# A change to a kernel

A Trainium2 kernel in raw Bass. Each change is traced through the code before it is run; then its result is given, and at the end why.

## The inputs

From the reference program:

~~~python
kernel_name = 'mk_gnn_preln_d2_gnn_r32_9a9099'
~~~

The reference program's inputs, by name, type and shape:

~~~text
x: float32 [50000, 128]
src: int32 [100000]
dst: int32 [100000]
edge_attr_64: float32 [1650000, 64]
L0_gnn_Wl1: float32 [128, 128]
L0_gnn_bl1: float32 [128]
L0_gnn_Wr1: float32 [128, 128]
L0_gnn_Wlh: float32 [2, 128, 128]
L0_gnn_blh: float32 [2, 128]
L0_gnn_Wrh: float32 [2, 128, 128]
L1_gnn_W: float32 [128, 128]
L1_gnn_att_src: float32 [128]
L1_gnn_att_dst: float32 [128]
L1_gnn_bias: float32 [128]
L1_gnn_We: float32 [64, 128]
L1_gnn_be: float32 [128]
~~~

## The kernel

This version passes the check below. Parts that the changes do not touch are left out, as marked.

~~~python
import concourse.bass as bass
from concourse import mybir
from contextlib import ExitStack
F32 = mybir.dt.float32
BF16 = mybir.dt.bfloat16
I32 = mybir.dt.int32
ALU = mybir.AluOpType
ACT = mybir.ActivationFunctionType
AX = mybir.AxisListType
P = 128
N = 50000
E = 100000
D = 128
TILE = 2 * P
NG = -(-N // TILE)
NPAD = NG * TILE
TAIL = N - (NG - 1) * TILE
BEYOND = 1 << 20
NW = 3
SG = 4
NSG = NG // SG
# ... lines 22 to 28 left out
RUN = 5 * P
# ... lines 30 to 37 left out
HALF = NG // 2
UNROLL = 12
WRING = UNROLL // SG * SW
MRING = 2 * SW
RING = 4
DEEP = 12
GRING = UNROLL // SG
NRING = 6
OWN = 7
NT = -(-N // P)
NE = -(-E // P)
TAIL_T = N - (NT - 1) * P
NAT_P, NAT = 125, 800
CW = 132
FAR = float(1 << 18)
NOWHERE = -1000.0
# ... lines 54 to 60 stand in the diff
        if i is not None and off < 0:
            i, off = i - 1, off + UNROLL
        self.i, self.off = i, off
        self.t = off if i is None else UNROLL * i + off
        self.b = off % 2
        self.r = off % RING
# ... lines 67 to 70 left out
        self.there = i is not None or 0 <= off < NG
# ... lines 72 to 76 left out
        self.win = [(own + n) % WRING for n in range(NW)]
        self.mw = [(own + n) % MRING for n in range(NW)]
        self.new = range(0 if self.m == 0 else 1, NW)
        self.parts = range(0 if self.k == 0 else 1, NW)
    def at(self, d):
        return Step(self.i, self.off + d)
    def uses(self, ring):
        return self.off // ring if self.i is None else (UNROLL // ring) * self.i + self.off // ring
def steps(eng, late, body):
    for t in range(NG + late):
        body(Step(None, t))
# ... lines 88 to 102 left out
def wait(eng, sem, value):
    if not isinstance(value, int) or value > 0:
        eng.wait_ge(sem, value)
# ... lines 106 to 110 left out
    def inc(self, instruction, by=1):
# ... lines 112 to 115 left out
    def at(self, n):
        return self.i * self.per + (self.base + n)
# ... lines 118 to 120 left out
def build(nc, x, src, dst, wl1, bl1, wr1, wlh, blh, wrh, w_gat, att_s, att_d, bias, out):
    ctx = ExitStack()
    with ctx:
        def sb(name, shape, dt=F32):
            return ctx.enter_context(nc.sbuf_tensor(name, shape, dt))
        def sem(name):
            return ctx.enter_context(nc.semaphore(name))
        tab = [nc.dram_tensor(f"tab{i}", [NPAD, D], F32).ap() for i in range(2)]
        turned = [nc.dram_tensor(f"turned{i}", [NG * P, TILE], F32).ap() for i in range(2)]
        inv_d = nc.dram_tensor("inv_d", [NG, TILE], F32).ap()
# ... lines 131 to 134 left out
        tab_c = nc.dram_tensor("tab_c", [NPAD, CW], F32).ap()
        x1_d = nc.dram_tensor("x1_d", [NPAD, D], F32).ap()
        ident = sb("ident", [P, P])
# ... lines 138 to 142 left out
        part = sb("part", [P, 2])
        thr = sb("thr", [P, 2])
        eps = sb("eps", [P, 1])
        w_raw = sb("w_raw", [P, 7, P])
        wcat = sb("wcat", [P, LAYERS, 2 * D])
        w_t = sb("w_t", [P, P])
        wg = sb("wg", [P, D + 2])
# ... lines 150 to 161 stand in the diff
        cmp_n = sb("cmp_n", [NAT_P, NAT])
        cmp_m = sb("cmp_m", [NAT_P, NAT])
        first = sb("first", [NAT_P, P])
# ... lines 165 to 177 left out
        in_tile = cut_w[0:HALF, 0:2 * RUN].rearrange("p (q e) -> p q e", q=2)
# ... lines 179 to 182 left out
        deg = sb("deg", [HALF, 2, TILE])
# ... lines 184 to 194 left out
        after = sb("after", [HALF, HWIN, P])
# ... lines 196 to 215 left out
        rows = sb("rows", [P, WRING, CW])
        sage = sb("sage", [P, 8960])
        x_g = sage[:, 0:7168].rearrange("p (r e) -> p r e", r=GR)
        own_t = sage[:, 0:1792].rearrange("p (v e) -> p v e", v=OWN)
        inv_b = sage[:, 1792:2816].rearrange("p (r e) -> p r e", r=RING)
# ... lines 221 to 226 stand in the diff
        h_c = sage[:, 5888:6400].rearrange("p (b j d) -> p b j d", b=2, j=2)
        h_t = sage[:, 6400:6912].rearrange("p (b e) -> p b e", b=2)
        g_c = sage[:, 6912:7968].rearrange("p (r j c) -> p r j c", r=RING, j=2)
        xin = sb("xin", [P, RING, 2, D])
# ... lines 231 to 236 stand in the diff
        own_c = own_w[:, :].rearrange("p (r j c) -> p r j c", r=DEEP, j=2)
        cut = cut_w[:, :].bitcast(BF16).rearrange("p (w n) -> p w n", w=WRING)
        prob = sage[:, 0:4608].rearrange("p (w n) -> p w n", w=MRING)
        node_of = sage[:, 4608:6144].bitcast(BF16).rearrange("p (r e) -> p r e", r=NRING)
        x1c = sage[:, 6144:7680].rearrange("p (r j d) -> p r j d", r=NRING, j=2)
        res = sage[:, 7680:8704].rearrange("p (r j d) -> p r j d", r=RING, j=2)
        part_o = sage[:, 8704:8960].rearrange("p (j d) -> p j d", j=2)
# ... lines 244 to 278 left out
        g_h = spare[:, 1556:1684]
        g_t = spare[:, 1684:1940]
        g_st = sb("g_st", [P, 6])
# ... lines 282 to 292 stand in the diff
        def pair(bk, w=D, stride=D):
            return bk[:, 0:2 * stride].rearrange("p (j w) -> p j w", j=2)[:, :, 0:w]
# ... lines 295 to 311 stand in the diff
            eng.wait_ge(row_ld[g.q], 16 * ((ph - 1) * gathered(g.q, NG) + gathered(g.q, g.t + 1)))
        def own_there(eng, g, ph):
            if ph == 1:
                eng.wait_ge(S["oc_a"], g.t + 1)
            else:
                eng.wait_ge(S[f"ol{g.v}"], 16 * ((ph - 2) * (NG // OWN) + g.uses(OWN) + 1))
        block = ctx.enter_context(nc.Block())
        def pair_rows(a, t):
# ... lines 320 to 325 stand in the diff
            eng.dma_start(d_nat[:, :], dst.rearrange("(p a) -> p a", a=NAT)).then_inc(S["nat_ld"], 16)
            eng.wait_ge(S["const_v"], 1)
            eng.dma_start(d_nxt[0:NAT_P - 1, :],
# ... lines 329 to 337 left out
            for a, to in zip((src, dst), edges):
                eng.dma_start(to[0:E].rearrange("(p a) -> p a", a=NAT), a.rearrange("(p a) -> p a", a=NAT)
                              ).then_inc(S["edge_st"], 16)
            for to in edges:
                eng.dma_start(to[E:EP].rearrange("(p a) -> p a", p=2), pad[:, :]).then_inc(S["edge_st"], 16)
# ... lines 343 to 357 left out
            for n, b in enumerate([bl1, blh[0, :], blh[1, :], bias]):
                eng.dma_start(b_bc[:, n, :], b.partition_broadcast(P)).then_inc(wt, 16)
# ... lines 360 to 363 left out
            for g in range(NSG):
                eng.wait_ge(S["h_a"], g + 1)
# ... lines 366 to 376 left out
            with eng.Else():
                general_sync(eng)
        def fast_sync(eng):
# ... lines 380 to 389 stand in the diff
                for v in range(OWN):
# ... lines 391 to 402 stand in the diff
                            wait(eng, S["ot_done"], g.t - RING + 1)
# ... lines 404 to 426 stand in the diff
                eng.wait_ge(S[f"stx{b}"], 16 * (NG // 2))
            def phase_c(s):
                for g in ahead(s, 4):
                    if g.there:
                        wait(eng, S["res_v"], g.t - DEEP + 1)
                        eng.dma_start(own_c[:, g.q, :, :], node_rows(tab_c, g.t)).then_inc(S[f"cl{g.q}"], 16)
# ... lines 433 to 439 stand in the diff
                    if o.last:
                        eng.dma_start(out[N - TAIL:N, :], res[0:TAIL, o.r, 0, :]).then_inc(S[f"out{o.r}"], 16)
                    else:
                        eng.dma_start(node_rows(out, o.t), res[:, o.r, :, :]).then_inc(S[f"out{o.r}"], 16)
            steps(eng, 8, phase_c)
            for r in range(RING):
                eng.wait_ge(S[f"out{r}"], 16 * NG // RING)
        def gpsimd_program(eng):
            g = S["const_g"]
            eng.memset(ident[:, :], 0.0).then_inc(g, 1)
# ... lines 450 to 454 left out
            eng.memset(shift_m[:, :, :], 0.0).then_inc(S["shift_g"], 1)
            eng.wait_ge(S["shift_g"], 1)
            for k in range(1, GROUP_ROWS):
                eng.affine_select(out=shift_m[:, k - 1, :], in_=shift_m[:, k - 1, :], compare_op=ALU.not_equal,
                                  fill=1.0, base=k, pattern=[[-1, HALF]], channel_multiplier=1).then_inc(S["shift_g"], 1)
            eng.memset(rows[:, :, :], 0.0).then_inc(S["zrow"], 1)
            eng.memset(low[:, :], 0.0).then_inc(S["low_g"], 1)
            eng.memset(g_row[:, :], 0.0).then_inc(S["low_g"], 1)
            eng.memset(g_dst[:, :], 0.0).then_inc(S["low_g"], 1)
            eng.memset(g_sum[:, :], 0.0).then_inc(S["low_g"], 1)
            eng.memset(g_new[:, :], 0.0).then_inc(S["low_g"], 1)
            eng.memset(g_node[:, :], 0.0).then_inc(S["low_g"], 1)
            eng.memset(g_x[:, :], 0.0).then_inc(S["low_g"], 1)
            eng.memset(g_init[:, :, :], 0.0).then_inc(S["low_g"], 1)
            eng.wait_ge(S["low_g"], 8)
            eng.affine_select(out=low[:, :], in_=low[:, :], compare_op=ALU.is_ge, fill=1.0,
                              base=0, pattern=[[1, P]], channel_multiplier=-1).then_inc(S["low_g"], 1)
            eng.memset(g_init[:, 1, D + 1:D + 2], -BIG).then_inc(S["low_g"], 1)
            eng.memset(g_node[:, D:D + 1], 1.0).then_inc(S["low_g"], 1)
# ... lines 474 to 493 left out
            to = [head[:, k, :] for k in range(4)] + [tail[:, 0, :], tail[:, 1, :], head[:, 4, :]]
# ... lines 495 to 504 left out
        def fast_gpsimd(eng):
            eng.wait_ge(S["zrow"], 1)
            eng.wait_ge(S["idx_g"], 1)
            for ph in range(1, LAYERS + 2):
                ka = (ph - 1) * NG
# ... lines 510 to 533 left out
        def scalar_program(eng):
            def weights():
                for n in range(7):
                    eng.wait_ge(S["wt_ps"], n + 1)
                    to = wcat[:, n // 2, (n % 2) * D:(n % 2 + 1) * D] if n < 6 else w_t[:, :]
                    eng.activation(to, bank[n][:, 0:P], ACT.Copy).then_inc(S["wt_cp"], 1)
                eng.activation(wg[:, 0:D], w_raw[:, 6, :], ACT.Copy).then_inc(S["wt_cp"], 1)
                eng.wait_ge(S["wt_ps"], 8)
                eng.activation(wg[:, D:D + 2], bank[0][:, 0:2], ACT.Copy).then_inc(S["wg_cp"], 1)
            for g in range(NSG + 1):
                if g == GAHEAD:
                    weights()
                if g < NSG:
                    eng.wait_ge(S["ln_v"], g + 1)
                    eng.activation(std[:, g % 2, :], mv[:, g % 2, :, 1], ACT.Sqrt, bias=eps[:, 0:1]
                                   ).then_inc(S["ln_a"], 1)
                o = g - 1
                if o >= 0:
                    eng.wait_ge(S["nmr_v"], o + 1)
# ... lines 553 to 555 left out
                    a.then_inc(S["h_a"], 1)
# ... lines 557 to 562 left out
        def fast_scalar(eng):
            def norm_scale(g, k):
                eng.wait_ge(S["ln_v"], k + 1)
                eng.activation(std[:, g.b, 0:2], mv[:, g.b, 0:2, 1], ACT.Sqrt, bias=eps[:, 0:1]
                               ).then_inc(S["ln_a"], 1)
            def norm(g, k, to, tile, at):
                eng.wait_ge(S["nmr_v"], k + 1)
                for j in range(2):
# ... lines 571 to 582 stand in the diff
                    for o in ahead(s, 2):
                        if ph == 1 and o.there:
                            eng.wait_ge(S["ot_done"], o.t + 1)
                            wait(eng, S["dense_done"], o.t - OWN + 1)
                            eng.activation(own_t[:, o.v, :].rearrange("p (n j) -> p j n", j=2),
                                           pair(ps_own[o.b], D, D), ACT.Copy).then_inc(S["oc_a"], 1)
                    o = s.at(-4)
# ... lines 590 to 606 stand in the diff
                eng.wait_ge(S[f"sq{v}"], 16 * (LAYERS - 1) * (NG // OWN))
# ... lines 608 to 641 stand in the diff
                    rows_there(eng, s, LAYERS + 1)
                    wait(eng, S["zm_done"], s.t - SG - 2)
                    for w in s.new:
                        a, b = columns(s, w)
                        m = eng.activation(score[:, s.mw[w], a:b], cut[:, s.win[w], a:b], ACT.Identity,
                                           bias=rows[:, s.win[w], D:D + 1])
                    m.then_inc(S["sc_a"], 1)
                o = s.at(-1)
                if o.there:
                    eng.wait_ge(S["mx_v"], o.t + 1)
                    wait(eng, S["br_done"], o.uses(SG) - 1)
                    eng.activation(node_of[:, o.n, :], ps_z[o.t % 3][:, :], ACT.Identity, scale=1.0 / CUT,
                                   bias=ones[:, 0:1]).then_inc(S["mt_a"], 1)
                    if s.k == 0:
                        eng.wait_ge(S["fs_v"], 10 * o.uses(SG) + 5)
                        eng.activation(pself[:, :], dself[:, :], ACT.Exp).then_inc(S["pf_a"], 1)
                o = s.at(-7)
                if o.there:
                    eng.wait_ge(S["hs_v"], 4 * o.uses(SG) + 4)
# ... lines 661 to 669 left out
        def tensor_program(eng):
            eng.wait_ge(S["const_g"], 4)
            eng.wait_ge(S["prep_ld"], 1)
            eng.transpose(bank[7][:, 0:NAT_P], first[:, :], ident[0:NAT_P, 0:NAT_P]).then_inc(S["first_ps"], 1)
# ... lines 674 to 696 left out
        def fast_tensor(eng):
            eng.wait_ge(S["wg_cp"], 1)
            eng.wait_ge(S["idx_g"], 2)
            def sums(s, ph):
                eng.wait_ge(S["mask_done"], (ph - 1) * NG + s.t + 1)
                wait(eng, S["sum_v"], kept(ph, s.t, len(ps_agg[ph])))
                rows_there(eng, s, ph)
                to = ps_agg[ph][s.t % len(ps_agg[ph])]
                for w, a, b in ((1, 0, TILE), (0, 0, P), (2, P, TILE)):
                    c = a if w == 1 else P - a
                    m = eng.matmul(to[:, a:b], rows[:, s.win[w], 0:D], mask[:, s.mw[w], c:c + b - a],
                                   start=(w == 1), stop=(w == 2))
                m.then_inc(S["agg_done"], 1)
            for ph in range(1, LAYERS):
                ka = (ph - 1) * NG
                def phase(s):
                    for o in ahead(s, 3):
                        if ph == 1 and o.there:
                            eng.wait_ge(S[f"x_ld{o.r}"], 16 * (o.uses(RING) + 1))
                            wait(eng, S["oc_a"], o.t - 1)
                            for j in range(2):
                                m = eng.transpose(ps_own[o.b][:, j * P:(j + 1) * P], xin[:, o.r, j, :], ident[:, :])
                            m.then_inc(S["ot_done"], 1)
# ... lines 720 to 722 left out
                    if o.there:
                        own_there(eng, o, ph)
                        eng.wait_ge(S["t_v"], ka + o.t + 1)
                        wait(eng, S["z_a"], kept(ph, o.t, len(ps_zz[ph])))
                        to = ps_zz[ph][o.t % len(ps_zz[ph])][:, 0:TILE]
                        eng.matmul(to, wcat[:, ph - 1, D:2 * D], own_t[:, o.v, :], start=True, stop=False)
                        eng.matmul(to, wcat[:, ph - 1, 0:D], agg_t[:, o.r, :], start=False, stop=True
                                   ).then_inc(S["dense_done"], 1)
                    o = s.at(-7)
# ... lines 732 to 778 stand in the diff
                    for j in range(2):
# ... lines 780 to 788 stand in the diff
                if s.there:
                    eng.wait_ge(S["sc_a"], s.t + 1)
                    wait(eng, S["mt_a"], s.t - 2)
                    for j in range(2):
                        for n in range(2):
                            m = eng.transpose(ps_z[s.t % 3][:, j * TILE + n * P:j * TILE + (n + 1) * P],
                                              score[:, s.mw[j + n], (1 - n) * P:(2 - n) * P], ident[:, :])
# ... lines 796 to 807 left out
                if o.there and s.k == 0:
                    eng.wait_ge(S["mt_a"], o.t + 1)
                    eng.wait_ge(S["fs_v"], 10 * o.uses(SG) + 10)
                    wait(eng, S["hs_v"], 4 * o.uses(SG))
# ... lines 812 to 820 left out
            steps(eng, 8, phase_c)
        def vector_program(eng):
            eng.memset(pad[:, :], BEYOND)
            eng.memset(d_nxt[:, :], N).then_inc(S["const_v"], 1)
# ... lines 825 to 831 stand in the diff
                seq[0] += 1
                ins.then_inc(S["prep_seq"], 1)
                eng.wait_ge(S["prep_seq"], seq[0])
            op(eng.tensor_copy(part[:, :], part_i[:, :]))
            op(eng.tensor_scalar(thr[:, 0:1], part[:, 0:1], 2.0 * TILE, None, ALU.mult))
            op(eng.tensor_scalar(thr[:, 1:2], part[:, 0:1], 2.0 * TILE, float(TILE), ALU.mult, ALU.add))
            eng.wait_ge(S["nat_ld"], 16)
            op(eng.tensor_scalar(first[:, :], ones[0:NAT_P, :], d_nat[:, 0:1], None, ALU.mult))
            eng.sem_inc(S["prep_ld"], 1)
# ... lines 841 to 859 left out
            eng.sem_inc(S["prep_v"], 1)
            def stats_g(g):
                eng.wait_ge(S[f"xg{g % GR}"], 16 * (g // GR + 1))
                wait(eng, S["ln_v"], g)
# ... lines 864 to 918 left out
            eng.sem_inc(S["chain_v"], 1)
# ... lines 920 to 926 left out
            for k in (2, 1):
                to = came[:, 0:1] if k > 1 else lead[:, 0:1]
# ... lines 929 to 1002 left out
        def fast_vector(eng, op, close_up):
            eng.wait_ge(S["low_g"], 11)
            def stats(g, k, tile, at):
                wait(eng, S["ln_v"], k)
# ... lines 1007 to 1009 left out
            def stats_end(g, k):
                eng.wait_ge(S["bn_v"], k + 1)
                if g.i is not None:
                    eng.sem_inc(S["turn_v"], 1)
                for j in range(2):
                    m = eng.bn_aggr(mv[:, g.b, j, :], bst[:, j, :])
                m.then_inc(S["ln_v"], 1)
            def scale(g, k):
                eng.wait_ge(S["ln_a"], k + 1)
                wait(eng, S["h_a"], k - 1)
                eng.reciprocal(rstd[:, g.b, 0:2], std[:, g.b, 0:2]).then_inc(S["rs_v"], 1)
            def shift(g, k):
                eng.wait_ge(S["rs_v"], k + 1)
                eng.scalar_tensor_tensor(nmr[:, g.b, 0:2], mv[:, g.b, 0:2, 0], -1.0, rstd[:, g.b, 0:2], ALU.mult,
                                         ALU.mult).then_inc(S["nmr_v"], 1)
            op(eng.tensor_tensor(in_tile[:, :, :], in_tile[:, :, :], valid[:, :, :], ALU.subtract))
            op(eng.tensor_tensor(w_a[:, :, :], iota[0:HALF, :].unsqueeze(1).to_broadcast([HALF, 2, RUN]),
                                 drel[:, :, :], ALU.subtract))
            op(eng.tensor_tensor(ends[:, :, :], w_a[:, :, :], in_tile[:, :, :], ALU.mult))
            for b in range(MOVES_S):
                close_up(ends, b)
# ... lines 1031 to 1037 stand in the diff
                    return
                a, b = columns(g, w)
                node = dcol[:, bass.ds(g.w + w, 1)]
                if value is None:
                    m = eng.tensor_scalar(to[:, g.mw[w], a:b], io[:, a:b], node, None, ALU.is_equal)
                else:
                    m = eng.tensor_scalar(to[:, g.win[w], a:b], io[:, a:b], node, value, ALU.not_equal, ALU.mult)
                if w == NW - 1:
                    m.then_inc(S[done], 1)
            def mask_part(g, ph, w):
                if g.there:
                    if w == 0:
                        wait(eng, S["agg_done"], kept(ph, g.t, 8))
                    masks(g, mask, iota, "mask_done", w, None)
            def with_own(o, ph):
                ka = (ph - 1) * NG
                eng.wait_ge(S["agg_done"], ka + o.t + 1)
                own_there(eng, o, ph)
                wait(eng, S["dense_done"], kept(ph, o.t, RING))
                ps = ps_agg[ph][o.t % len(ps_agg[ph])]
                eng.tensor_tensor(agg_t[:, o.r, :], ps[:, 0:TILE], own_t[:, o.v, :], ALU.add).then_inc(S["sum_v"], 1)
            def mean(o, ph):
                eng.wait_ge(S["sum_v"], (ph - 1) * NG + o.t + 1)
                eng.wait_ge(S[f"il{o.r}"], 16 * ((ph - 1) * (NG // RING) + o.uses(RING) + 1))
                eng.tensor_tensor(agg_t[:, o.r, :], agg_t[:, o.r, :], inv_b[:, o.r, :], ALU.mult
# ... lines 1063 to 1068 stand in the diff
                    if s.t == 0:
                        for g in (s, s.at(1), s.at(2)):
                            for w in range(NW):
                                mask_part(g, ph, w)
                    if o.there:
                        with_own(o, ph)
                    mask_part(s.at(3), ph, 0)
                    mask_part(s.at(3), ph, 1)
                    mask_part(s.at(3), ph, 2)
                    if o.there:
                        mean(o, ph)
                    f = s.at(-5)
# ... lines 1081 to 1099 stand in the diff
                eng.wait_ge(S[f"sq{v}"], 16 * (LAYERS - 1) * (NG // OWN))
# ... lines 1101 to 1133 stand in the diff
                    eng.tensor_tensor(x1b[:, b.b, :, :], x1[:, b.r, :, :],
# ... lines 1135 to 1141 stand in the diff
                        if w == 0:
                            wait(eng, S["pr_a"], g.t - DEEP + 1)
                        masks(g, cut, iota_b, "cut_v", w, -CUT)
                if s.i is None and s.t == 0:
# ... lines 1146 to 1150 left out
                if front:
                    for n in range(SG):
                        f = s.at(n - SG)
                        eng.wait_ge(S[f"cl{f.q}"], 16 * (f.uses(DEEP) + 1))
# ... lines 1155 to 1158 left out
                    wait(eng, S["br_done"], o.uses(SG))
                    eng.wait_ge(S["mx_v"], o.t + 1)
                    eng.tensor_tensor(top[:, :], mx[:, :], oc[:, :, D], ALU.max).then_inc(fs, 1)
                    wait(eng, S["pf_a"], o.uses(SG))
# ... lines 1163 to 1259 left out
        def general_sync(eng):
            v_base = 0
            eng.wait_ge(S["low_g"], 11)
            for ph in range(LAYERS + 2):
                ld, st = Count(S[f"gn_ld{ph}"]), Count(S[f"gn_st{ph}"])
# ... lines 1265 to 1292 left out
                    eng.sem_inc(S["turn_s"], 1)
# ... lines 1294 to 1297 left out
        def general_gpsimd(eng):
            stored = {0: 32, 1: 32, 2: 32, 3: 48}
            v_base = 0
            for ph in range(LAYERS + 1):
                ld, rw, st = Count(S[f"ge_ld{ph}"]), Count(S[f"ge_rows{ph}"]), Count(S[f"ge_st{ph}"])
# ... lines 1303 to 1416 left out
        def general_vector(eng):
# ... lines 1418 to 1429 left out
            def sums(ph):
                kb = NE * (ph - 1)
                with eng.Fori(0, NE) as i:
                    ev.begin(8, i)
                    def o(ins):
                        ev.inc(ins)
                        eng.wait_ge(S["ge_v"], ev.now())
                    edge_ids(o, i, kb)
                    eng.wait_ge(S["ge_m"], i * 2 + (2 * kb + 1))
                    o(eng.tensor_scalar(same[:, :], bank[0][:, 0:P], df[:, 0:1], None, ALU.is_equal))
                    first_of(o)
                    eng.wait_ge(S["ge_m"], i * 2 + (2 * kb + 2))
                    eng.wait_ge(S[f"ge_rows{ph - 1}"], i * 32 + 32)
                    o(eng.tensor_tensor(g_new[:, 0:D + 1], g_sum[:, 0:D + 1], bank[1][:, 0:D + 1], ALU.add))
                ev.end(NE)
# ... lines 1445 to 1473 left out
            for ph in range(LAYERS + 2):
# ... lines 1475 to 1482 left out
                def body(t, n):
# ... lines 1484 to 1490 left out
                            eng.sem_inc(S["turn_v"], 1)
# ... lines 1492 to 1500 left out
                    elif ph <= LAYERS:
# ... lines 1502 to 1506 left out
                        to = g_node[:, 0:D] if ph < LAYERS else wide[:, :]
# ... lines 1508 to 1555 left out
~~~

## The check

Each version is built for the chip and then run in the instruction-level simulator with its race detector on. The run must end, and the outputs must be finite and agree with the reference within bounds. A version can fail by a data race, a semaphore race, a deadlock, NaN or inf, wrong values, a read of memory that it has not written, or a refusal by the build. The simulator fills memory that was never written with NaN and refuses most reads of bytes that still belong to an earlier tile. The race detector takes semaphore waits and drains, with what follows from them, as order. Queue order serves between TensorE's matmuls and transposes, except in the row-tile case below; on another engine it does not order a compute instruction's write after an earlier compute instruction's read, whatever the distance. It also counts as data races, when nothing orders them, two engines on one PSUM bank and 32-partition quadrant, reads included; two matmuls from different row tiles of one tiling mode into one bank and quadrant; and two Pool instructions in which different Q7 cores both read or both write the same 16 partitions, the cores being counted from each operand's start partition. A wait on an engine's compute instruction covers its earlier compute instructions. Most reads of SBUF or PSUM bytes last written under another tensor's name are refused, padding included.

## Change 1, to the kernel above

~~~diff
--- before.py
+++ after.py
@@ -54,7 +54,6 @@
 BIG = 2.0 ** 126
 CUT = 2.0 ** 100
 LAYERS = 3
-SP = 3
 EP = (E // (RUN + 1) + 2) * (RUN + 1)
 class Step:
     def __init__(self, i, off):
@@ -150,12 +149,6 @@
         att = sb("att", [P, 2])
         b_bc = sb("b_bc", [P, LAYERS + 1, D])
         b_col = sb("b_col", [P, LAYERS - 1])
-        ones_b = sb("ones_b", [P, P], BF16)
-        b_part = sb("b_part", [SP, SP, D], BF16)
-        b_rest = sb("b_rest", [SP, 2, D])
-        b_sum = sb("b_sum", [SP, D])
-        b_row = sb("b_row", [SP, 2, D], BF16)
-        is_part = sb("is_part", [SP, SP])
         d_nat = sb("d_nat", [NAT_P, NAT], I32)
         d_nxt = sb("d_nxt", [NAT_P, NAT], I32)
         s_nat = sb("s_nat", [NAT_P, NAT], I32)
@@ -221,6 +214,7 @@
         agg_t = sage[:, 2816:3840].rearrange("p (r e) -> p r e", r=RING)
         new_t = sage[:, 3840:5632].rearrange("p (v e) -> p v e", v=OWN)
         new_h = sage[:, 5632:6656].rearrange("p (r j d) -> p r j d", r=RING, j=2)
+        w_out = sage[:, 6656:8448].rearrange("p (v j d) -> p v j d", v=OWN, j=2)
         act = sage[:, 3840:4352].rearrange("p (b j d) -> p b j d", b=2, j=2)
         x1 = sage[:, 4352:5376].rearrange("p (r j d) -> p r j d", r=RING, j=2)
         x1b = sage[:, 5376:5888].rearrange("p (b j d) -> p b j d", b=2, j=2)
@@ -231,6 +225,9 @@
         mask = sb("mask", [P, MRING, TILE])
         bst = sb("bst", [P, GJ, 6])
         mv = sb("mv", [P, 2, GJ, 2])
+        t_b = sb("t_b", [P, 2, 2, D])
+        deg_n = sb("deg_n", [P, 4, HALF])
+        inv_n = sb("inv_n", [P, 4, HALF])
         std = sb("std", [P, 2, GJ])
         rstd = sb("rstd", [P, 2, GJ])
         nmr = sb("nmr", [P, 2, GJ])
@@ -282,11 +279,13 @@
         g_mv = sb("g_mv", [P, 2])
         g_out = spare[:, 1940:2068]
         bank = [ctx.enter_context(nc.psum_tensor(f"bank{i}", [P, 512], F32)) for i in range(8)]
-        ps_agg = [None, bank[0:2], bank[0:3], bank[0:2]]
-        ps_zz = [None, bank[3:5], bank[3:6], bank[3:5]]
+        ps_agg = [None, bank[0:2], bank[0:3]]
+        ps_zz = [None, bank[3:5], bank[3:6]]
         ps_own = [bank[2], bank[5]]
+        ps_deg = bank[2]
         ps_n = bank[6:8]
-        ps_g = [bank[2], bank[5]]
+        ps_y = bank[0:4]
+        ps_g = bank[4:6]
         ps_z = [bank[0], bank[1], bank[3]]
         ps_e = bank[2]
         ps_o = bank[4:8]
@@ -295,17 +294,19 @@
         names = ("const_g const_v prep_v prep_ld nat_ld src_ld nxt_ld wt_ld row_ld run_ld "
                  "wt_ps wt_cp first_ps idx_g ix_ps front_d net_v pk_st win_ld end_v deg_v inv_st "
                  "x_ld0 x_ld1 x_ld2 x_ld3 xg0 xg1 xg2 xg3 xg4 xg5 xg6 hg0 hg1 hg2 hg3 hg4 hg5 hg6 ol0 ol1 ol2 ol3 ol4 ol5 ol6 il0 il1 il2 il3 ot_done oc_a mask_done agg_done "
-                 "sum_v t_v l_v z_a n_cp sq0 sq1 sq2 sq3 sq4 sq5 sq6 b_v ln_v ln_a rs_v nmr_v h_a tr_done ht_cp dense_done wg_done g_cp st0 st1 st2 "
+                 "sum_v t_v l_v y_v w_v z_a dn_ps dn_v n_cp sq0 sq1 sq2 sq3 sq4 sq5 sq6 b_v ln_v ln_a rs_v nmr_v h_a tr_done ht_cp dense_done wg_done g_cp st0 st1 st2 "
                  "st3 x1_v x1b_v stx0 stx1 "
                  "one_v turn cl0 cl1 cl2 cl3 cl4 cl5 cl6 cl7 cl8 cl9 cl10 cl11 cx0 cx1 cx2 cx3 cx4 cx5 cut_v sc_a zm_done "
                  "mx_v mt_a fs_v pf_a br_done hs_v pr_a t1_v "
                  "pv_done res_v cd_v bn_v out0 out1 out2 out3 zrow flag_v flag_ps wg_cp flag_rdy "
-                 "ge_v ge_a ge_m gn_v gn_a "
-                 "gn_m low_g edge_st prep_seq turn_v turn_s chain_v chain_ps shift_g").split()
+                 "ge_v ge_a "
+                 "low_g edge_st prep_seq turn_v turn_s chain_v chain_ps shift_g").split()
         S = {n: sem(n) for n in names}
         general = [f"ge_{n}{k}" for k in range(LAYERS + 1) for n in ("ld", "rows", "st")]
         general += [f"gn_{n}{k}" for k in range(LAYERS + 2) for n in ("ld", "st")]
         main = [f"{n}{k}" for n, ring in (("ol", OWN), ("sq", OWN), ("il", RING), ("cl", RING)) for k in range(ring)]
+        general += ["ge_m", "gn_v", "gn_a", "gn_m"]
+        main += ["dn_v", "y_v", "w_v", "dn_ps"]
         S.update((n, S[of]) for n, of in zip(general, main, strict=True))
         row_ld = [sem(f"row_ld{q}") for q in range(DEEP)]
         def rows_there(eng, g, ph):
@@ -320,6 +321,9 @@
             return a[t * TILE:(t + 1) * TILE, :].rearrange("(p j) d -> p j d", j=2)
         def kept(ph, t, ring):
             return (ph - 1) * NG + max(t - ring + 1, 0)
+        def of_node(a, t):
+            u, q = t // 2, t % 2
+            return [a[:, 2 * q + j, u:u + 1] for j in range(2)]
         def node_rows(a, t):
             return a[bass.ds(t * TILE, TILE), :].rearrange("(j p) d -> p j d", j=2)
         def sync_program(eng):
@@ -380,10 +384,9 @@
             def load_x(s):
                 ld = S[f"x_ld{s.r}"]
                 if s.last:
-                    eng.dma_start(xin[0:TAIL // 2, s.r, :, :],
-                                  x[N - TAIL:N, :].rearrange("(p j) d -> p j d", j=2)).then_inc(ld, 16)
+                    eng.dma_start(xin[0:TAIL, s.r, 0, :], x[N - TAIL:N, :]).then_inc(ld, 16)
                 else:
-                    eng.dma_start(xin[:, s.r, :, :], pair_rows(x, s.t)).then_inc(ld, 16)
+                    eng.dma_start(xin[:, s.r, :, :], node_rows(x, s.t)).then_inc(ld, 16)
             for g in range(GR):
                 eng.wait_ge(S[f"hg{g}"], 16 * len(range(g, NSG, GR)))
             for ph in range(1, LAYERS + 1):
@@ -391,12 +394,16 @@
                     wait(eng, S[f"sq{v}"], 16 * (ph - 1) * (NG // OWN))
                 def load(g):
                     if ph > 1:
-                        wait(eng, S["dense_done"], kept(ph, g.t, OWN))
+                        wait(eng, S["dense_done" if ph < LAYERS else "agg_done"], kept(ph, g.t, OWN))
                         eng.dma_start(own_t[:, g.v, :], turned[(ph - 1) % 2][g.t * P:(g.t + 1) * P, :]
                                       ).then_inc(S[f"ol{g.v}"], 16)
-                    wait(eng, S["t_v"], kept(ph, g.t, RING))
-                    eng.dma_start(inv_b[:, g.r, :], inv_d[g.t, :].partition_broadcast(P)
-                                  ).then_inc(S[f"il{g.r}"], 16)
+                    if ph < LAYERS:
+                        wait(eng, S["t_v"], kept(ph, g.t, RING))
+                        eng.dma_start(inv_b[:, g.r, :], inv_d[g.t, :].partition_broadcast(P)
+                                      ).then_inc(S[f"il{g.r}"], 16)
+                    else:
+                        wait(eng, S["x1_v"], g.t - RING + 1)
+                        load_x(g)
                 def phase(s):
                     for g in ahead(s, 5):
                         if ph == 1 and g.there:
@@ -404,23 +411,19 @@
                             eng.dma_start(xin[:, g.r, :, :], pair_rows(tab[0], g.t)).then_inc(S[f"x_ld{g.r}"], 16)
                     if ph == 1 and s.t == 0:
                         eng.wait_ge(S["deg_v"], 1)
-                        eng.dma_start(inv_d[:, :].rearrange("(u q) e -> u (q e)", q=2),
-                                      deg[:, :, :].rearrange("u q e -> u (q e)")).then_inc(S["inv_st"], 16)
+                        eng.dma_start(inv_d[:, :].rearrange("(u q) e -> u q e", q=2), in_tile[:, :, 0:TILE]
+                                      ).then_inc(S["inv_st"], 16)
                         eng.wait_ge(S["inv_st"], 16)
                     for g in ahead(s, 2):
                         if g.there:
                             load(g)
-                    g = s.at(-2)
-                    if ph == LAYERS and g.there:
-                        wait(eng, S["x1_v"], g.t - RING + 1)
-                        load_x(g)
-                    o = s.at(-6)
+                    o = s.at(-4)
                     if ph == LAYERS and o.there:
                         eng.wait_ge(S["x1b_v"], o.t + 1)
                         eng.dma_start(pair_rows(x1_d, o.t), x1b[:, o.b, :, :]).then_inc(S[f"stx{o.b}"], 16)
                 if ph == LAYERS:
-                    eng.wait_ge(S["oc_a"], NG)
-                steps(eng, 6 if ph == LAYERS else 0, phase)
+                    eng.wait_ge(S["ot_done"], NG)
+                steps(eng, 4 if ph == LAYERS else 0, phase)
             for r in range(RING):
                 eng.wait_ge(S[f"st{r}"], 16 * (LAYERS * NG // RING))
             for b in range(2):
@@ -433,7 +436,7 @@
                 g = s.at(-3)
                 if g.there:
                     wait(eng, S["res_v"], g.t - NRING + 1)
-                    eng.dma_start(x1c[:, g.n, :, :], node_rows(x1_d, g.t)).then_inc(S[f"cx{g.n}"], 16)
+                    eng.dma_start(x1c[:, g.n, :, :], pair_rows(x1_d, g.t)).then_inc(S[f"cx{g.n}"], 16)
                 o = s.at(-8)
                 if o.there:
                     eng.wait_ge(S["res_v"], o.t + 1)
@@ -571,12 +574,18 @@
                     a = eng.activation(to[:, j, :], tile[:, at, j, :], ACT.Relu,
                                        bias=nmr[:, g.b, j:j + 1], scale=rstd[:, g.b, j:j + 1])
                 a.then_inc(S["h_a"], 1)
-            def store_t(o, ph, done):
-                eng.wait_ge(done, max(ph - 1, 0) * NG + o.t + 1)
-                eng.dma_start(turned[ph % 2][o.t * P:(o.t + 1) * P, :], new_t[:, o.v, :]).then_inc(S[f"sq{o.v}"], 16)
-            def store_h(o, ph, done):
-                eng.wait_ge(done, max(ph - 1, 0) * NG + o.t + 1)
-                eng.dma_start(pair_rows(tab[ph % 2], o.t), new_h[:, o.r, :, :]).then_inc(S[f"st{o.r}"], 16)
+            def store_t(o, ph):
+                if ph == 1:
+                    eng.wait_ge(S["l_v"], o.t + 1)
+                    of = new_t[:, o.v, :]
+                else:
+                    eng.wait_ge(S["w_v"], o.t + 1)
+                    of = w_out[:, o.v, :, :].rearrange("p j d -> p (j d)")
+                eng.dma_start(turned[ph % 2][o.t * P:(o.t + 1) * P, :], of).then_inc(S[f"sq{o.v}"], 16)
+            def store_h(o, ph):
+                eng.wait_ge(S["n_cp"], (ph - 1) * NG + o.t + 1)
+                to = pair_rows(tab[1], o.t) if ph == 1 else node_rows(tab[0], o.t)
+                eng.dma_start(to, new_h[:, o.r, :, :]).then_inc(S[f"st{o.r}"], 16)
             for ph in range(1, LAYERS):
                 ka = (ph - 1) * NG
                 def phase(s):
@@ -590,17 +599,24 @@
                     if o.there:
                         eng.wait_ge(S["dense_done"], ka + o.t + 1)
                         wait(eng, S["tr_done"], kept(ph, o.t, OWN))
-                        wait(eng, S[f"sq{o.v}"], 16 * ((ph - 1) * (NG // OWN) + o.uses(OWN)))
+                        if ph == 1:
+                            wait(eng, S[f"sq{o.v}"], 16 * o.uses(OWN))
+                        else:
+                            wait(eng, S[f"sq{o.v}"], 16 * (NG // OWN))
                         eng.activation(new_t[:, o.v, :], ps_zz[ph][o.t % len(ps_zz[ph])][:, 0:TILE], ACT.Identity,
                                        bias=b_col[:, ph - 1:ph]).then_inc(S["z_a"], 1)
                     o = s.at(-8)
                     if o.there:
                         eng.wait_ge(S["tr_done"], ka + o.t + 1)
                         wait(eng, S[f"st{o.r}"], 16 * ((ph - 1) * (NG // RING) + o.uses(RING)))
-                        eng.activation(new_h[:, o.r, :, :], pair(ps_n[o.b], D, D), ACT.Copy).then_inc(S["n_cp"], 1)
-                        store_t(o, ph, S["l_v"])
+                        eng.activation(new_h[:, o.r, :, :], pair(ps_n[o.b], D, D if ph == 1 else TILE), ACT.Copy
+                                       ).then_inc(S["n_cp"], 1)
+                        if ph == 1:
+                            store_t(o, ph)
                     if s.at(-9).there:
-                        store_h(s.at(-9), ph, S["n_cp"])
+                        store_h(s.at(-9), ph)
+                        if ph > 1:
+                            store_t(s.at(-9), ph)
                 steps(eng, 9, phase)
             ka = (LAYERS - 1) * NG
             for v in range(OWN):
@@ -608,34 +624,35 @@
             for r in range(RING):
                 eng.wait_ge(S[f"st{r}"], 16 * (LAYERS - 1) * (NG // RING))
             def phase_3(s):
-                o = s.at(-4)
+                o = s.at(-1)
                 if o.there:
-                    eng.wait_ge(S["dense_done"], ka + o.t + 1)
+                    eng.wait_ge(S["agg_done"], ka + o.t + 1)
                     wait(eng, S["x1_v"], o.t - 1)
-                    eng.activation(act[:, o.b, :, :], pair(ps_zz[LAYERS][o.b], D, D), ACT.Copy).then_inc(S["z_a"], 1)
-                if s.at(-5).there:
-                    norm_scale(s.at(-5), NSG + s.t - 5)
-                o = s.at(-6)
+                    eng.activation(act[:, o.b, :, :].rearrange("p j d -> p (j d)"), ps_y[o.t % len(ps_y)][:, 0:TILE],
+                                   ACT.Copy).then_inc(S["z_a"], 1)
+                o = s.at(-3)
                 if o.there:
                     wait(eng, S["tr_done"], ka + o.t - 1)
                     norm(o, NSG + o.t, h_c[:, o.b, :, :], x1, o.r)
-                o = s.at(-8)
+                if s.at(-2).there:
+                    norm_scale(s.at(-2), NSG + s.t - 2)
+                o = s.at(-5)
                 if o.there:
                     eng.wait_ge(S["tr_done"], ka + o.t + 1)
                     wait(eng, S["wg_done"], o.t - 1)
                     eng.activation(h_t[:, o.b, :], ps_n[o.b][:, 0:TILE], ACT.Copy).then_inc(S["ht_cp"], 1)
-                o = s.at(-10)
+                o = s.at(-7)
                 if o.there:
                     eng.wait_ge(S["wg_done"], o.t + 1)
                     eng.wait_ge(S[f"st{o.r}"], 16 * ((LAYERS - 1) * (NG // RING) + o.uses(RING)))
                     eng.activation(g_c[:, o.r, :, 0:D + 2], pair(ps_g[o.b], D + 2, TILE), ACT.Copy
                                    ).then_inc(S["g_cp"], 1)
-                o = s.at(-11)
+                o = s.at(-8)
                 if o.there:
                     eng.wait_ge(S["g_cp"], o.t + 1)
-                    eng.dma_start(pair_rows(tab_c, o.t), g_c[:, o.r, :, :]).then_inc(S[f"st{o.r}"], 16)
+                    eng.dma_start(node_rows(tab_c, o.t), g_c[:, o.r, :, :]).then_inc(S[f"st{o.r}"], 16)
             eng.wait_ge(S["one_v"], 1)
-            steps(eng, 11, phase_3)
+            steps(eng, 8, phase_3)
             def phase_c(s):
                 if s.there:
                     eng.wait_ge(S["cut_v"], s.t + 1)
@@ -732,47 +749,54 @@
                     if o.there:
                         eng.wait_ge(S["l_v"], ka + o.t + 1)
                         wait(eng, S["n_cp"], kept(ph, o.t, 2))
-                        for j in range(2):
-                            m = eng.transpose(ps_n[o.b][:, j * P:(j + 1) * P],
-                                              new_t[:, o.v, :].rearrange("p (n j) -> p j n", j=2)[:, j, :],
-                                              ident[:, :])
+                        if ph == 1:
+                            for j in range(2):
+                                m = eng.transpose(ps_n[o.b][:, j * P:(j + 1) * P],
+                                                  new_t[:, o.v, :].rearrange("p (n j) -> p j n", j=2)[:, j, :],
+                                                  ident[:, :])
+                        else:
+                            wait(eng, S["w_v"], o.t - 1)
+                            for j in range(2):
+                                m = eng.matmul(ps_n[o.b][:, j * TILE:(j + 1) * TILE], new_t[:, o.v, j * P:(j + 1) * P],
+                                               wcat[:, LAYERS - 1, :], start=True, stop=True)
                         m.then_inc(S["tr_done"], 1)
                 steps(eng, 7, phase)
                 if ph == 1:
                     eng.wait_ge(S["oc_a"], NG)
+                    for q in range(2):
+                        for j in range(2):
+                            at = (2 * q + j) * HALF
+                            m = eng.transpose(ps_deg[:, at:at + HALF], deg[:, q, j * P:(j + 1) * P], ident[0:HALF, 0:HALF])
+                    m.then_inc(S["dn_ps"], 1)
                     eng.wait_ge(S["sum_v"], NG)
                     eng.wait_ge(S["z_a"], NG)
+                    eng.wait_ge(S["dn_v"], 1)
             ka = (LAYERS - 1) * NG
             eng.wait_ge(S["sum_v"], ka)
             eng.wait_ge(S["z_a"], ka)
             eng.wait_ge(S["n_cp"], ka)
-            eng.wait_ge(S["b_v"], 1)
+            eng.wait_ge(S["w_v"], NG)
             def phase_3(s):
                 if s.there:
-                    sums(s, LAYERS)
-                o = s.at(-3)
-                if o.there:
-                    own_there(eng, o, LAYERS)
-                    eng.wait_ge(S["t_v"], ka + o.t + 1)
-                    eng.wait_ge(S["z_a"], kept(LAYERS, o.t, 2))
-                    to = ps_zz[LAYERS][o.b]
-                    eng.matmul(to[:, 0:TILE], ones_b[0:SP, :], b_row[:, :, :].rearrange("p j d -> p (j d)"),
-                               start=True, stop=False)
+                    own_there(eng, s, LAYERS)
+                    wait(eng, S["z_a"], kept(LAYERS, s.t, len(ps_y)))
+                    to = ps_y[s.t % len(ps_y)]
+                    eng.matmul(to[:, 0:TILE], ident[:, :], own_t[:, s.v, :], start=True, stop=False)
+                    eng.wait_ge(S["mask_done"], ka + s.t + 1)
+                    rows_there(eng, s, LAYERS)
                     for j in range(2):
-                        of_j = to[:, j * D:(j + 1) * D]
-                        eng.matmul(of_j, own_t[:, o.v, :].rearrange("p (n j) -> p j n", j=2)[:, j, :],
-                                   wcat[:, LAYERS - 1, D:2 * D], start=False, stop=False)
-                        m = eng.matmul(of_j, agg_t[:, o.r, :].rearrange("p (n j) -> p j n", j=2)[:, j, :],
-                                       wcat[:, LAYERS - 1, 0:D], start=False, stop=(j == 1))
-                    m.then_inc(S["dense_done"], 1)
-                o = s.at(-7)
+                        for n in range(2):
+                            m = eng.matmul(to[:, j * D:(j + 1) * D], mask[:, s.mw[j + n], (1 - n) * P:(2 - n) * P],
+                                           rows[:, s.win[j + n], 0:D], start=False, stop=(j == 1 and n == 1))
+                    m.then_inc(S["agg_done"], 1)
+                o = s.at(-4)
                 if o.there:
                     eng.wait_ge(S["h_a"], NSG + o.t + 1)
                     wait(eng, S["ht_cp"], o.t - 1)
                     for j in range(2):
                         m = eng.transpose(ps_n[o.b][:, j * P:(j + 1) * P], h_c[:, o.b, j, :], ident[:, :])
                     m.then_inc(S["tr_done"], 1)
-                o = s.at(-9)
+                o = s.at(-6)
                 if o.there:
                     eng.wait_ge(S["ht_cp"], o.t + 1)
                     wait(eng, S["g_cp"], o.t - 1)
@@ -780,9 +804,8 @@
                         m = eng.matmul(ps_g[o.b][:, j * TILE:j * TILE + D + 2], h_t[:, o.b, j * P:(j + 1) * P],
                                        wg[:, :], start=True, stop=True)
                     m.then_inc(S["wg_done"], 1)
-            steps(eng, 9, phase_3)
+            steps(eng, 6, phase_3)
             eng.wait_ge(S["g_cp"], NG)
-            eng.wait_ge(S["sum_v"], LAYERS * NG)
             eng.wait_ge(S["ht_cp"], NG)
             eng.wait_ge(S["z_a"], LAYERS * NG)
             def phase_c(s):
@@ -825,7 +848,6 @@
             eng.memset(ones[:, :], 1.0).then_inc(S["const_v"], 1)
             eng.memset(eps[:, :], 1e-5).then_inc(S["const_v"], 1)
             eng.memset(stat[:, :], 0.0).then_inc(S["const_v"], 1)
-            eng.memset(ones_b[:, :], 1.0).then_inc(S["const_v"], 1)
             eng.wait_ge(S["const_g"], 4)
             seq = [0]
             def op(ins):
@@ -1031,7 +1053,7 @@
             op(eng.tensor_copy(deg[:, :, 0:1], ends[:, :, 0:1]))
             op(eng.tensor_tensor(deg[:, :, 1:TILE], ends[:, :, 1:TILE], ends[:, :, 0:TILE - 1], ALU.subtract))
             op(eng.tensor_scalar(deg[:, :, :], deg[:, :, :], 1.0, 1.0, ALU.add, ALU.max))
-            op(eng.reciprocal(deg[:, :, :], deg[:, :, :]))
+            op(eng.reciprocal(in_tile[:, :, 0:TILE], deg[:, :, :]))
             eng.sem_inc(S["deg_v"], 1)
             def masks(g, to, io, done, w, value):
                 if w not in g.new:
@@ -1063,6 +1085,19 @@
                                   ).then_inc(S["t_v"], 1)
             def leaky(at):
                 eng.scalar_tensor_tensor(at, at, 0.01, at, ALU.mult, ALU.max).then_inc(S["l_v"], 1)
+            def weigh(f):
+                eng.wait_ge(S["tr_done"], NG + f.t + 1)
+                prod = ps_n[f.b][:, :].rearrange("p (j w) -> p j w", j=2)
+                wait(eng, S["w_v"], f.t - 1)
+                eng.tensor_tensor(t_b[:, f.b, :, :], prod[:, :, D:2 * D],
+                                  b_bc[:, LAYERS - 1, :].unsqueeze(1).to_broadcast([P, 2, D]), ALU.add
+                                  ).then_inc(S["b_v"], 1)
+                eng.wait_ge(S["b_v"], f.t + 1)
+                wait(eng, S[f"sq{f.v}"], 16 * (NG // OWN + f.uses(OWN)))
+                for j, n in enumerate(of_node(deg_n, f.t)):
+                    m = eng.scalar_tensor_tensor(w_out[:, f.v, j, :], t_b[:, f.b, j, :], n, prod[:, j, 0:D],
+                                                 ALU.mult, ALU.add)
+                m.then_inc(S["w_v"], 1)
             for ph in range(1, LAYERS):
                 def phase(s):
                     o = s.at(-1)
@@ -1081,19 +1116,15 @@
                     if f.there:
                         eng.wait_ge(S["z_a"], (ph - 1) * NG + f.t + 1)
                         leaky(new_t[:, f.v, :])
-                steps(eng, 5, phase)
-            for k in range(SP):
-                op(eng.tensor_scalar(is_part[:, k:k + 1], part[0:SP, 0:1], float(k), None, ALU.is_equal))
-            op(eng.tensor_copy(b_rest[:, 0, :], b_bc[0:SP, LAYERS - 1, :]))
-            for k in range(SP):
-                op(eng.tensor_copy(b_part[:, k, :], b_rest[:, k % 2, :]))
-                if k < SP - 1:
-                    op(eng.tensor_tensor(b_rest[:, (k + 1) % 2, :], b_rest[:, k % 2, :], b_part[:, k, :], ALU.subtract))
-            op(eng.tensor_scalar(b_sum[:, :], b_part[:, 0, :], is_part[:, 0:1], None, ALU.mult))
-            op(eng.scalar_tensor_tensor(b_sum[:, :], b_part[:, 1, :], is_part[:, 1:2], b_sum[:, :], ALU.mult, ALU.add))
-            op(eng.scalar_tensor_tensor(b_sum[:, :], b_part[:, 2, :], is_part[:, 2:3], b_sum[:, :], ALU.mult, ALU.add))
-            op(eng.tensor_copy(b_row[:, 0, :], b_sum[:, :]))
-            eng.tensor_copy(b_row[:, 1, :], b_sum[:, :]).then_inc(S["b_v"], 1)
+                    f = s.at(-8)
+                    if ph > 1 and f.there:
+                        weigh(f)
+                if ph > 1:
+                    eng.wait_ge(S["dn_ps"], 1)
+                    op(eng.tensor_copy(deg_n[:, :, :].rearrange("p k u -> p (k u)"), ps_deg[:, 0:4 * HALF]))
+                    op(eng.reciprocal(inv_n[:, :, :], deg_n[:, :, :]))
+                    eng.sem_inc(S["dn_v"], 1)
+                steps(eng, 5 if ph == 1 else 8, phase)
             for r in range(RING):
                 eng.wait_ge(S[f"st{r}"], 16 * (LAYERS - 1) * (NG // RING))
             for v in range(OWN):
@@ -1101,33 +1132,30 @@
             eng.memset(g_c[:, :, :, D + 2:CW], 1.0).then_inc(S["one_v"], 1)
             def phase_3(s):
                 ka = (LAYERS - 1) * NG
-                o, f = s.at(-1), s.at(-5)
+                f = s.at(-2)
                 if s.t == 0:
                     for g in (s, s.at(1), s.at(2)):
                         for w in range(NW):
                             mask_part(g, LAYERS, w)
-                if o.there:
-                    with_own(o, LAYERS)
+                mask_part(s.at(3), LAYERS, 0)
                 if f.there:
                     eng.wait_ge(S["z_a"], ka + f.t + 1)
-                    leaky(act[:, f.b, :, :])
-                mask_part(s.at(3), LAYERS, 0)
+                    y = act[:, f.b, :, :]
+                    eng.scalar_tensor_tensor(y, y, 0.01, y, ALU.mult, ALU.max).then_inc(S["y_v"], 1)
+                mask_part(s.at(3), LAYERS, 1)
                 if f.there:
-                    eng.wait_ge(S["l_v"], ka + f.t + 1)
+                    eng.wait_ge(S["y_v"], f.t + 1)
                     eng.wait_ge(S[f"x_ld{f.r}"], 16 * (NG // RING + f.uses(RING) + 1))
                     wait(eng, S["h_a"], NSG + f.t - RING + 1)
-                    eng.tensor_tensor(x1[:, f.r, :, :], act[:, f.b, :, :], xin[:, f.r, :, :], ALU.add
-                                      ).then_inc(S["x1_v"], 1)
-                mask_part(s.at(3), LAYERS, 1)
-                if o.there:
-                    mean(o, LAYERS)
+                    for j, n in enumerate(of_node(inv_n, f.t)):
+                        m = eng.scalar_tensor_tensor(x1[:, f.r, j, :], act[:, f.b, j, :], n, xin[:, f.r, j, :],
+                                                     ALU.mult, ALU.add)
+                    m.then_inc(S["x1_v"], 1)
+                mask_part(s.at(3), LAYERS, 2)
                 if f.there:
                     eng.wait_ge(S["x1_v"], f.t + 1)
                     stats(f, NSG + f.t, x1, f.r)
-                mask_part(s.at(3), LAYERS, 2)
-                if f.there:
-                    stats_end(f, NSG + f.t)
-                b = s.at(-6)
+                b = s.at(-3)
                 if b.there:
                     scale(b, NSG + b.t)
                     wait(eng, S[f"stx{b.b}"], 16 * b.uses(2))
@@ -1135,7 +1163,9 @@
                                       b_bc[:, LAYERS, :].unsqueeze(1).to_broadcast([P, 2, D]), ALU.add
                                       ).then_inc(S["x1b_v"], 1)
                     shift(b, NSG + b.t)
-            steps(eng, 6, phase_3)
+                if f.there:
+                    stats_end(f, NSG + f.t)
+            steps(eng, 3, phase_3)
             def phase_c(s):
                 def cut_part(g, w):
                     if g.there:
~~~

### Trace

1. Hunks in order.
- The `SP`, `ones_b`, `b_part` … `is_part` declarations go.
- A view `w_out` = `sage[:, 6656:8448]` arrives, with `t_b`, `deg_n` and `inv_n`.
- Banks: `ps_agg` and `ps_zz` lose their layer-3 entries. `ps_deg` = bank 2, `ps_y` = banks 0-3, `ps_g` = banks 4-5; `ps_n` stays on banks 6-7.
- Semaphores: `y_v w_v dn_ps dn_v` are added, and four general names are aliased to four main ones.
- Sync: x loads by `node_rows`; inverse degrees leave from `in_tile`; layer 3 has no `inv_b` load; x1c uses `pair_rows`.
- Scalar: `store_t` and `store_h` split by phase; the phase-2 copy has stride TILE; phase 3 is shortened.
- Tensor: phase 2 multiplies by `wcat[:, 2, :]` in place of the transposes; degree transposes are added; phase 3 accumulates in `ps_y`.
- Vector: `weigh`, the `deg_n`/`inv_n` preparation, and a shorter phase 3.

2. Is the algebra sound? Layer 3 wants leaky(Wl·(own+agg)/deg + Wr·own + b). `weigh` forms `t_b` = Wr·h + b, then `t_b*deg + prod[:, j, 0:D]`. Adding the gathered Wl rows gives deg times the wanted argument. Leaky ReLU commutes with a positive factor, and `deg` is at least 1 by `ALU.max`, so `inv_n` afterwards gives the result.

3. Do the mask matmuls cover the same windows? Old `sums`: w=1 over columns 0:256; w=0 over 0:128 with mask columns 128:256; w=2 over 128:256 with mask columns 0:128. New, j=0: n=0 takes window 0 columns 128:256, n=1 takes window 1 columns 0:128. For j=1: n=0 takes window 1 columns 128:256, n=1 takes window 2 columns 0:128. These are identical. The identity matmul has `start=True` over 256 columns and all 128 partitions, so the later `start=False` writes accumulate.

4. Layouts. N=50000 gives NG=196, HALF=98, TAIL=80. Phase 2 puts node j*128+p at row p of half j. `node_rows(tab[0])` stores it by true node. `turned[0]` holds (j d) per p and comes back the same way. `x1_d` is written and read by `pair_rows`, a round trip. `tab_c` moves to `node_rows`, which matches `h_c`. The tail load fills 80 partitions of j=0; the rest holds finite phase-1 data.

5. Degrees. Four transposes [98,128] into `ps_deg[:, at:at+98]` use 392 of 512 columns. Index 2q+j, u matches `of_node` and `(u q)`. Bank 2 was `ps_own[0]` and `oc_a >= NG` frees it. Vector reads it after `dn_ps`, and Tensor waits `dn_v` before phase 2 uses bank 2. The wait `sum_v >= NG` is met by phase-1 work, so there is no cycle.

6. Semaphore lists: general 12+10+4 = 26; main 7+7+4+4+4 = 26, so `strict=True` holds. The removed `b_v` wait is replaced by `w_v >= NG`; `b_v` now counts per tile inside `weigh`.

7. `new_t` and `w_out` reuse. In phase 2 `new_t` is no longer stored; Scalar waits `sq >= 16*28` and `tr_done`. Slot v of `w_out` waits `16 * (NG // OWN + f.uses(OWN))`: 448 first, 464 next. The next store on that semaphore follows `w_v`, so counts do not mix. The `g_c` memset follows the complete `sq` and `st` waits.

8. Who reads `ps_n` in phase 2? Tensor writes bank 6+b and increments `tr_done`. Scalar in `s.at(-8)`:
`eng.wait_ge(S["tr_done"], ka + o.t + 1)`, an `st` wait, then `eng.activation(new_h[...], pair(ps_n[o.b], D, TILE), ACT.Copy)`.
Vector in `weigh`, also at `s.at(-8)`:
`eng.wait_ge(S["tr_done"], NG + f.t + 1)`, `wait(eng, S["w_v"], f.t - 1)`, then `tensor_tensor(t_b..., prod[:, :, D:2 * D], ...)` and two `scalar_tensor_tensor` reading `prod[:, j, 0:D]`.
Both take the whole 128 partitions of one bank on the same `tr_done` value. Does anything else order them?

9. Tile 0: both wait for `tr_done` 197. Scalar's `st0` wait is for phase-1 stores, 16*49, which no phase-2 Vector work feeds. Vector's `w_v` wait is nonpositive and vanishes. Neither waits on `n_cp` or on this tile's `w_v`.

10. Indirect order, tile 100. Vector reaches `weigh(100)` in step 108, after leaky for tile 103, which waits on `z_a` of tile 103. Scalar issues that in step 107, and the `n_cp` copy of tile 98 was in step 106. That covers copies up to 98, not 100. In the other direction, Scalar's copy of 100 sits in step 108 after `z_a` of tile 104. That one needs `dense_done` of 104, so `t_v` of 104, which Vector issues in step 105, before `weigh(100)`. Scalar's `store_t(s.at(-9))` in step 107 waits on `w_v` of tile 98. `w_v` of tile 100 is awaited only in step 109, after the copy. Neither direction closes.

11. Could Tensor's bank reuse help? `n_cp` and `w_v` gate its write of tile 102 into that bank, after both readers. It orders each reader against the next write only. The last tile, 195, is the same: both readers start from `tr_done` 392.

12. The column ranges differ in part, but that does not matter. The PSUM page of the Trainium skill says a ScalarE read with a VectorE read on one bank and quadrant collides even at disjoint columns, and the check counts reads too.

13. Phase 3, briefly. `ps_y` banks 0-3 start after `sum_v`, `z_a`, `n_cp` and `w_v` are complete. Scalar reads bank t%4 at step t+1, alone; Vector works from `act` in SBUF. Act slot reuse waits `x1_v >= o.t - 1`, and Scalar at step s needs tile s-3, which Vector finishes in step s-1. `norm(s-3)` needs `nmr_v` from Vector's step s, whose `ln_a` was raised in Scalar's step s-1. No cycle shows.

14. Weighing: the arithmetic, layouts, capacities and phase-3 pipeline trace clean. The fault is in phase 2. ScalarE's copy and VectorE's `weigh` read one `ps_n` bank, all four quadrants, with no order between them for any tile. It comes before layer 3 begins and stands on every schedule, since no semaphore path exists. The forecast is a data race in the PSUM bank sense.

Verdict before the run: it fails with a data race (chance of passing: 6 in 100).

### Result

The version failed with a data race.

~~~text
PsumBankConflict: PSUM bank conflict (core 0): Activation READ(bank6) and the earlier DVE READ(bank6) both use PSUM bank 6, partitions 0-31, and nothing orders them: the earlier instruction is DVE instruction #2089 and engine Activation is only synchronized with DVE instructions through #2073.
Prior Instruction I-39591 : DVE TensorTensor wait:S[tr_done]>=197 out=[dt.float32@t_b_set:[[512, 128], [1, 256]]] in=[dt.float32@bank6_set+128:[[512, 128], [256, 2], [1, 128]], dt.float32@b_bc_set+256:[[512, 128], [0, 2], [1, 128]]] op=AluOpType.add  update:S[b_v]++1
Current Instruction I-13759 : ACT Activation wait:S[st0]>=784 out=[dt.float32@sage_set+5632:[[8960, 128], [1, 256]]] in=[dt.float32@bank6_set:[[512, 128], [256, 2], [1, 128]], 0, 1, 0] func=ActivationFunctionType.Copy  update:S[n_cp]++1
~~~

## Trying a fix

Steps 8 to 10 found it: DVE #2089, `weigh(0)`, waits `tr_done` 197; ACT's copy shows `st0` 784; both read bank 6. One reader must wait for the other; waiting in `weigh` on `n_cp` needs one line and leaves Tensor's gates alone.

~~~diff
--- before.py
+++ after.py
@@ -1088,4 +1088,5 @@
             def weigh(f):
                 eng.wait_ge(S["tr_done"], NG + f.t + 1)
+                eng.wait_ge(S["n_cp"], NG + f.t + 1)
                 prod = ps_n[f.b][:, :].rearrange("p (j w) -> p j w", j=2)
                 wait(eng, S["w_v"], f.t - 1)
~~~

ScalarE's copy of tile t raises `n_cp` to NG+t+1 before any read in `weigh(t)`; its copy of t+2 needs `tr_done`, which Tensor raises after `w_v` of t. Both directions close. The new risk is a cycle, but the copy in step t+8 needs `w_v` only up to tile t-2 and vector work before step t+8. A second, hidden fault in phase 3 is the main doubt. Chance of passing: 83 in 100.

The patched version passed the check.

The pass confirms the race was the only fault the check met; the patched version was not run on a chip. The patch cures it: `weigh` starts after the copy of its tile, and `w_v` already guards the bank's refill. It gives up the overlap of those two readers and nothing of the change. The `tr_done` wait in `weigh` is now implied. Making the copy wait on `w_v` of its tile is another place, untried.

## Why change 1 failed

The deciding rule is in the check's text and in the PSUM page of the Trainium skill: two engines on one bank and quadrant conflict, reads and disjoint columns included. Before the change Scalar's copy was the only reader of `ps_n` in layer 2, and `n_cp` guarded the refill. A chip would be harmed when the reads overlap: that page measured a ScalarE read with a VectorE read on trn2 raising `PSUM_COLLISION` in 20 of 20 executes, with mostly wrong data for colliding readers. This kernel on a chip: not run.

The trace in hindsight. The forecast before the first run was right. Steps 8 to 12 decided it and hold.

Step 4 is false in a side remark: "the rest holds finite phase-1 data". Tile 195 uses `xin` slot 3, which layer 3 had already refilled in full with x rows of tile 191; the bytes are finite, but not from phase 1. Recounted and holding: 26 names on each side in step 6, 448 and 464 in step 7, tile 98 as the last covered copy in step 10, and 392 in step 11.

The failing run says nothing on the layer-3 pipeline of step 13. The patched version ran through it and passed the check, so the check met no fault behind the first one there.

To carry over. When a change gives one quadrant of a PSUM bank a second reader on another engine, check that one read is ordered after the other's completion, by a wait or by a chain of waits. A shared producer semaphore, or waits that only guard the bank's next refill, do not order the two reads.
